# Running the tail of the expert block loop under runtime conditions, from a block count taken in the plan stage

A Trainium2 kernel in Tile, reviewed for correctness before it was run.

## The reference

~~~python
import numpy as np
import jax
import jax.numpy as jnp
def _softmax(x, axis=-1):
    return jax.nn.softmax(x, axis=axis)
def _gelu(x):
    return jax.nn.gelu(x, approximate=True)
def _silu(x):
    return jax.nn.silu(x)
def _sigmoid(x):
    return jax.nn.sigmoid(x)
def _layernorm(x, axis=-1, eps=1e-05):
    m = jnp.mean(x, axis=axis, keepdims=True)
    v = jnp.var(x, axis=axis, keepdims=True)
    return (x - m) / jnp.sqrt(v + eps)
def _scatter_add(tgt, idx, src, axis=0):
    return tgt.at[idx].add(src)
def _segment_sum(src, seg, n):
    return jax.ops.segment_sum(src, seg, n)
kernel_name = 'mk_adaln_ffn_d2_seqx_r2_8f540e'
def setup_inputs(seed: int=0):
    np.random.seed(seed)
    _w = jnp.asarray
    def _rec_inputs():
        import jax
        import jax.numpy as jnp
        _rk = jax.random.key(seed)
        x = -0.000125 + 0.9999 * jax.random.normal(jax.random.fold_in(_rk, 1), (4, 1024, 1024), jnp.float32)
        _lenS = 1024 - jax.random.randint(jax.random.fold_in(_rk, 7), (4,), 0, max(1, 1024 // 4) + 1, jnp.int32)
        _lenS2 = 1024 - jax.random.randint(jax.random.fold_in(_rk, 8), (4,), 0, max(1, 1024 // 4) + 1, jnp.int32)
        fside_BxSxS_0 = -1.52775e-05 + 0.999936 * jax.random.normal(jax.random.fold_in(_rk, 11), (4, 1024, 1024), jnp.float32)
        cond_512 = -5.03954e-05 + 1.00559 * jax.random.normal(jax.random.fold_in(_rk, 12), (4, 256), jnp.float32)
        return (x, fside_BxSxS_0, cond_512)
    x, fside_BxSxS_0, cond_512 = _rec_inputs()
    def _L0_cond_setup():
        import jax, jax.numpy as jnp
        from jax import lax
        import numpy as np
        B, T, C, TD = (8, 1024, 1024, 256)
        def _bi_wkv(r, k, v, w, u, time_emb):
            tf = jax.nn.sigmoid(jnp.sum(time_emb, axis=-1))[:, None, None]
            decay = jnp.exp(-jnp.exp(w.astype(jnp.float32)))[None, :] * (0.5 + 0.5 * tf[:, :, 0])
            kf = k.astype(jnp.float32)
            vf = v.astype(jnp.float32)
            ek = jnp.exp(jnp.minimum(kf, 30.0))
            ekv = ek * vf
            def step(carry, x):
                a, b = carry
                ekv_t, ek_t = x
                a = a * decay + ekv_t
                b = b * decay + ek_t
                return ((a, b), (a, b))
            ekv_t = jnp.swapaxes(ekv, 0, 1)
            ek_t = jnp.swapaxes(ek, 0, 1)
            init = (jnp.zeros_like(decay), jnp.zeros_like(decay))
            _, (nf, df) = lax.scan(step, init, (ekv_t, ek_t))
            _, (nb, db) = lax.scan(step, init, (ekv_t, ek_t), reverse=True)
            nf = jnp.swapaxes(nf, 0, 1)
            df = jnp.swapaxes(df, 0, 1)
            nb = jnp.swapaxes(nb, 0, 1)
            db = jnp.swapaxes(db, 0, 1)
            euk = jnp.exp(jnp.minimum(u.astype(jnp.float32)[None, None, :] + kf, 30.0))
            num = nf + nb - ekv + euk * vf
            den = df + db - ek + euk
            base = jax.nn.sigmoid(r.astype(jnp.float32)) * (num / jnp.maximum(den, 1e-08))
            out = base * (0.8 + 0.2 * tf)
            return out.astype(r.dtype)
        key = jax.random.key(seed)
        ks = jax.random.split(key, 6)
        return {'r': jax.random.normal(ks[0], (B, T, C), dtype=jnp.float32), 'k': jax.random.normal(ks[1], (B, T, C), dtype=jnp.float32), 'v': jax.random.normal(ks[2], (B, T, C), dtype=jnp.float32), 'w': jax.random.normal(ks[3], (C,), dtype=jnp.float32), 'u': jax.random.normal(ks[4], (C,), dtype=jnp.float32), 'time_emb': jax.random.normal(ks[5], (B, TD), dtype=jnp.float32)}
    _L0_cond_all = _L0_cond_setup()
    _L0_cond_in = {k: v for k, v in _L0_cond_all.items() if k in ('w', 'u')}
    del _L0_cond_all
    def _L0_ffn_setup():
        import jax, jax.numpy as jnp
        import numpy as np
        key = jax.random.key(seed)
        k1, k2, k3, k4 = jax.random.split(key, 4)
        B, S, D_IN, D_OUT = (4, 2048, 1024, 1024)
        x = jax.random.normal(k1, (B, S, D_IN), dtype=jnp.float32)
        weight = jax.random.normal(k2, (D_OUT, D_IN), dtype=jnp.float32) * 0.02
        scale_weight = jax.random.uniform(k3, (D_OUT,), dtype=jnp.float32, minval=0.5, maxval=1.5)
        bias = jax.random.normal(k4, (D_OUT,), dtype=jnp.float32) * 0.02
        return {'x': x, 'weight': weight, 'scale_weight': scale_weight, 'bias': bias}
    _L0_ffn_all = _L0_ffn_setup()
    _L0_ffn_in = {k: v for k, v in _L0_ffn_all.items() if k in ('weight', 'scale_weight', 'bias')}
    del _L0_ffn_all
    def _L1_cond_setup():
        import jax, jax.numpy as jnp
        from jax import lax
        import numpy as np
        B, T, C, TD = (8, 1024, 1024, 256)
        def _bi_wkv(r, k, v, w, u, time_emb):
            tf = jax.nn.sigmoid(jnp.sum(time_emb, axis=-1))[:, None, None]
            decay = jnp.exp(-jnp.exp(w.astype(jnp.float32)))[None, :] * (0.5 + 0.5 * tf[:, :, 0])
            kf = k.astype(jnp.float32)
            vf = v.astype(jnp.float32)
            ek = jnp.exp(jnp.minimum(kf, 30.0))
            ekv = ek * vf
            def step(carry, x):
                a, b = carry
                ekv_t, ek_t = x
                a = a * decay + ekv_t
                b = b * decay + ek_t
                return ((a, b), (a, b))
            ekv_t = jnp.swapaxes(ekv, 0, 1)
            ek_t = jnp.swapaxes(ek, 0, 1)
            init = (jnp.zeros_like(decay), jnp.zeros_like(decay))
            _, (nf, df) = lax.scan(step, init, (ekv_t, ek_t))
            _, (nb, db) = lax.scan(step, init, (ekv_t, ek_t), reverse=True)
            nf = jnp.swapaxes(nf, 0, 1)
            df = jnp.swapaxes(df, 0, 1)
            nb = jnp.swapaxes(nb, 0, 1)
            db = jnp.swapaxes(db, 0, 1)
            euk = jnp.exp(jnp.minimum(u.astype(jnp.float32)[None, None, :] + kf, 30.0))
            num = nf + nb - ekv + euk * vf
            den = df + db - ek + euk
            base = jax.nn.sigmoid(r.astype(jnp.float32)) * (num / jnp.maximum(den, 1e-08))
            out = base * (0.8 + 0.2 * tf)
            return out.astype(r.dtype)
        key = jax.random.key(seed)
        ks = jax.random.split(key, 6)
        return {'r': jax.random.normal(ks[0], (B, T, C), dtype=jnp.float32), 'k': jax.random.normal(ks[1], (B, T, C), dtype=jnp.float32), 'v': jax.random.normal(ks[2], (B, T, C), dtype=jnp.float32), 'w': jax.random.normal(ks[3], (C,), dtype=jnp.float32), 'u': jax.random.normal(ks[4], (C,), dtype=jnp.float32), 'time_emb': jax.random.normal(ks[5], (B, TD), dtype=jnp.float32)}
    _L1_cond_all = _L1_cond_setup()
    _L1_cond_in = {k: v for k, v in _L1_cond_all.items() if k in ('w', 'u')}
    del _L1_cond_all
    def _L1_ffn_setup():
        import jax, jax.numpy as jnp
        import numpy as np
        from jax import lax
        H = 1024
        I = 512
        E = 32
        K = 4
        SH_I = 1024
        EPS = 1e-06
        def _rmsnorm(x, w, eps=EPS):
            var = jnp.mean(jnp.square(x.astype(jnp.float32)), axis=-1, keepdims=True)
            return (x * lax.rsqrt(var + eps)).astype(x.dtype) * w
        key = jax.random.key(seed)
        ks = jax.random.split(key, 8)
        s = lambda d: 1.0 / np.sqrt(d)
        return {'x': jax.random.normal(ks[0], (2, 1024, H), jnp.float32), 'norm_w': jnp.ones((H,), jnp.float32), 'router_w': jax.random.normal(ks[1], (E, H), jnp.float32) * s(H), 'w1': jax.random.normal(ks[2], (E, H, 2 * I), jnp.float32) * s(H), 'w2': jax.random.normal(ks[3], (E, I, H), jnp.float32) * s(I), 'sg': jax.random.normal(ks[4], (H, SH_I), jnp.float32) * s(H), 'su': jax.random.normal(ks[5], (H, SH_I), jnp.float32) * s(H), 'sd': jax.random.normal(ks[6], (SH_I, H), jnp.float32) * s(SH_I)}
    _L1_ffn_all = _L1_ffn_setup()
    _L1_ffn_in = {k: v for k, v in _L1_ffn_all.items() if k in ('norm_w', 'router_w', 'w1', 'w2', 'sg', 'su', 'sd')}
    del _L1_ffn_all
    return {'x': x, 'fside_BxSxS_0': fside_BxSxS_0, 'cond_512': cond_512, 'L0_cond_w': _L0_cond_in['w'], 'L0_cond_u': _L0_cond_in['u'], 'L0_ffn_weight': _L0_ffn_in['weight'], 'L0_ffn_scale_weight': _L0_ffn_in['scale_weight'], 'L0_ffn_bias': _L0_ffn_in['bias'], 'L1_cond_w': _L1_cond_in['w'], 'L1_cond_u': _L1_cond_in['u'], 'L1_ffn_norm_w': _L1_ffn_in['norm_w'], 'L1_ffn_router_w': _L1_ffn_in['router_w'], 'L1_ffn_w1': _L1_ffn_in['w1'], 'L1_ffn_w2': _L1_ffn_in['w2'], 'L1_ffn_sg': _L1_ffn_in['sg'], 'L1_ffn_su': _L1_ffn_in['su'], 'L1_ffn_sd': _L1_ffn_in['sd']}
def reference(x, fside_BxSxS_0, cond_512, L0_cond_w, L0_cond_u, L0_ffn_weight, L0_ffn_scale_weight, L0_ffn_bias, L1_cond_w, L1_cond_u, L1_ffn_norm_w, L1_ffn_router_w, L1_ffn_w1, L1_ffn_w2, L1_ffn_sg, L1_ffn_su, L1_ffn_sd):
    import jax
    import jax.numpy as jnp
    def _L0_cond_ref(r, k, v, w, u, time_emb):
        import jax, jax.numpy as jnp
        from jax import lax
        import numpy as np
        B, T, C, TD = (8, 1024, 1024, 256)
        def _bi_wkv(r, k, v, w, u, time_emb):
            tf = jax.nn.sigmoid(jnp.sum(time_emb, axis=-1))[:, None, None]
            decay = jnp.exp(-jnp.exp(w.astype(jnp.float32)))[None, :] * (0.5 + 0.5 * tf[:, :, 0])
            kf = k.astype(jnp.float32)
            vf = v.astype(jnp.float32)
            ek = jnp.exp(jnp.minimum(kf, 30.0))
            ekv = ek * vf
            def step(carry, x):
                a, b = carry
                ekv_t, ek_t = x
                a = a * decay + ekv_t
                b = b * decay + ek_t
                return ((a, b), (a, b))
            ekv_t = jnp.swapaxes(ekv, 0, 1)
            ek_t = jnp.swapaxes(ek, 0, 1)
            init = (jnp.zeros_like(decay), jnp.zeros_like(decay))
            _, (nf, df) = lax.scan(step, init, (ekv_t, ek_t))
            _, (nb, db) = lax.scan(step, init, (ekv_t, ek_t), reverse=True)
            nf = jnp.swapaxes(nf, 0, 1)
            df = jnp.swapaxes(df, 0, 1)
            nb = jnp.swapaxes(nb, 0, 1)
            db = jnp.swapaxes(db, 0, 1)
            euk = jnp.exp(jnp.minimum(u.astype(jnp.float32)[None, None, :] + kf, 30.0))
            num = nf + nb - ekv + euk * vf
            den = df + db - ek + euk
            base = jax.nn.sigmoid(r.astype(jnp.float32)) * (num / jnp.maximum(den, 1e-08))
            out = base * (0.8 + 0.2 * tf)
            return out.astype(r.dtype)
        return _bi_wkv(r, k, v, w, u, time_emb)
    def _L0_ffn_ref(x, weight, scale_weight, bias):
        import jax, jax.numpy as jnp
        import numpy as np
        w = weight * scale_weight[:, None]
        out = jnp.einsum('bsi,oi->bso', x, w) + bias
        return out
    def _L1_cond_ref(r, k, v, w, u, time_emb):
        import jax, jax.numpy as jnp
        from jax import lax
        import numpy as np
        B, T, C, TD = (8, 1024, 1024, 256)
        def _bi_wkv(r, k, v, w, u, time_emb):
            tf = jax.nn.sigmoid(jnp.sum(time_emb, axis=-1))[:, None, None]
            decay = jnp.exp(-jnp.exp(w.astype(jnp.float32)))[None, :] * (0.5 + 0.5 * tf[:, :, 0])
            kf = k.astype(jnp.float32)
            vf = v.astype(jnp.float32)
            ek = jnp.exp(jnp.minimum(kf, 30.0))
            ekv = ek * vf
            def step(carry, x):
                a, b = carry
                ekv_t, ek_t = x
                a = a * decay + ekv_t
                b = b * decay + ek_t
                return ((a, b), (a, b))
            ekv_t = jnp.swapaxes(ekv, 0, 1)
            ek_t = jnp.swapaxes(ek, 0, 1)
            init = (jnp.zeros_like(decay), jnp.zeros_like(decay))
            _, (nf, df) = lax.scan(step, init, (ekv_t, ek_t))
            _, (nb, db) = lax.scan(step, init, (ekv_t, ek_t), reverse=True)
            nf = jnp.swapaxes(nf, 0, 1)
            df = jnp.swapaxes(df, 0, 1)
            nb = jnp.swapaxes(nb, 0, 1)
            db = jnp.swapaxes(db, 0, 1)
            euk = jnp.exp(jnp.minimum(u.astype(jnp.float32)[None, None, :] + kf, 30.0))
            num = nf + nb - ekv + euk * vf
            den = df + db - ek + euk
            base = jax.nn.sigmoid(r.astype(jnp.float32)) * (num / jnp.maximum(den, 1e-08))
            out = base * (0.8 + 0.2 * tf)
            return out.astype(r.dtype)
        return _bi_wkv(r, k, v, w, u, time_emb)
    def _L1_ffn_ref(x, norm_w, router_w, w1, w2, sg, su, sd):
        import jax, jax.numpy as jnp
        import numpy as np
        from jax import lax
        H = 1024
        I = 512
        E = 32
        K = 4
        SH_I = 1024
        EPS = 1e-06
        def _rmsnorm(x, w, eps=EPS):
            var = jnp.mean(jnp.square(x.astype(jnp.float32)), axis=-1, keepdims=True)
            return (x * lax.rsqrt(var + eps)).astype(x.dtype) * w
        B, S, _ = x.shape
        residual = x
        h = _rmsnorm(x, norm_w)
        flat = h.reshape(-1, H)
        T = flat.shape[0]
        logits = flat.astype(jnp.float32) @ router_w.T
        scores = jax.nn.softmax(logits, axis=-1)
        topk_w, topk_ids = lax.top_k(scores, K)
        topk_w = topk_w / jnp.sum(topk_w, axis=-1, keepdims=True)
        ids = topk_ids.reshape(-1)
        sort_idx = jnp.argsort(ids)
        tok_idx = sort_idx // K
        xs = jnp.take(flat, tok_idx, axis=0)
        group_sizes = jnp.bincount(ids, length=E).astype(jnp.int32)
        gu = lax.ragged_dot(xs, w1, group_sizes)
        g, u = jnp.split(gu, 2, axis=-1)
        act = jax.nn.silu(g) * u
        ys = lax.ragged_dot(act, w2, group_sizes)
        y = jnp.zeros((T * K, H), ys.dtype).at[sort_idx].set(ys)
        routed = jnp.sum(y.reshape(T, K, H) * topk_w[..., None].astype(ys.dtype), axis=1)
        shared = jax.nn.silu(flat @ sg) * (flat @ su) @ sd
        out = residual + (routed + shared).reshape(B, S, H)
        return out
    x = x + _L0_ffn_ref(_L0_cond_ref(x, fside_BxSxS_0, fside_BxSxS_0, L0_cond_w, L0_cond_u, cond_512), L0_ffn_weight, L0_ffn_scale_weight, L0_ffn_bias)
    x = x + _L1_ffn_ref(_L1_cond_ref(x, fside_BxSxS_0, fside_BxSxS_0, L1_cond_w, L1_cond_u, cond_512), L1_ffn_norm_w, L1_ffn_router_w, L1_ffn_w1, L1_ffn_w2, L1_ffn_sg, L1_ffn_su, L1_ffn_sd)
    return x
_drawn_inputs = setup_inputs
def setup_inputs(seed=0):
    import zlib
    import numpy as np
    out = dict(_drawn_inputs(seed))
    spreads = {'L1_ffn_norm_w': (1.0, 0.2)}
    factors = {}
    for name, (base, spread) in spreads.items():
        noise = np.random.default_rng([zlib.crc32(name.encode()), seed]).standard_normal(out[name].shape)
        drawn = base * np.exp(spread * noise) if base else spread * noise
        out[name] = jnp.asarray(drawn.astype(out[name].dtype))
    for name, factor in factors.items():
        out[name] = (out[name] * factor).astype(out[name].dtype)
    return out
~~~

## The kernel before

This version passed the check below.

~~~python
from contextlib import ExitStack
import concourse.bass as bass
import concourse.tile as tile
from concourse import mybir
from concourse.masks import make_identity
from concourse._compat import with_exitstack
FP = mybir.dt.float32
I32 = mybir.dt.int32
U32 = mybir.dt.uint32
AF = mybir.ActivationFunctionType
ALU = mybir.AluOpType
AX = mybir.AxisListType
PSUM = bass.MemoryType.PSUM
DRAM = bass.MemoryType.DRAM
SP = mybir.EngineType.SP
PE = mybir.EngineType.PE
P = 128
CH = 512
BLK = 128
NSLOT = 3
TOPK = 4
EPS = 1e-6
E30 = float.fromhex("0x1.37047090f8b1ep+43")
@with_exitstack
def kernel_body(
    ctx: ExitStack,
    tc: tile.TileContext,
    xT: bass.AP,
    fT: bass.AP,
    cond: bass.AP,
    vecs: dict,
    w0: bass.AP,
    rw: bass.AP,
    w1: bass.AP,
    w2: bass.AP,
    sg: bass.AP,
    su: bass.AP,
    sd: bass.AP,
    out: bass.AP,
):
    nc = tc.nc
    B, C, T = xT.shape
    TD = cond.shape[1]
    E = w1.shape[0]
    I = w2.shape[1]
    SI = sg.shape[1]
    NT = B * T
    NC = C // P
    NI = I // P
    NSI = SI // P
    NTT = NT // P
    NCH = T // CH
    NB = (NT * TOPK) // BLK + E - 1
    BPE = NT // BLK
    NG = -(-NB // P)
    assert BLK == P and I == 512 and E * BPE * BLK < 1 << 24
    const = ctx.enter_context(tc.tile_pool(name="const", bufs=1))
    dram = ctx.enter_context(tc.tile_pool(name="dram", bufs=1, space=DRAM))
    hT_d = dram.tile([NC, P, NT], FP, name="hT_d")
    resT_d = dram.tile([NC, P, NT], FP, name="resT_d")
    baseT_d = dram.tile([NC, P, NT], FP, name="baseT_d")
    h_d = dram.tile([NT, C], FP, name="h_d")
    slots_d = dram.tile([E * BPE * BLK, 1], I32, name="slots_d")
    ys_d = dram.tile([NB * BLK, C], FP, name="ys_d")
    ident = const.tile([P, P], FP, name="ident")
    make_identity(nc, ident)
    ones = const.tile([P, P], FP, name="ones")
    nc.gpsimd.memset(ones, 1.0)
    before = const.tile([P, P], FP, name="before")
    nc.gpsimd.memset(before, 1.0)
    nc.gpsimd.affine_select(
        out=before, in_=before, pattern=[[1, P]], compare_op=ALU.is_gt, fill=0.0, base=0, channel_multiplier=-1
    )
    iota_i = const.tile([P, E], I32, name="iota_i")
    nc.gpsimd.iota(iota_i, pattern=[[1, E]], base=0, channel_multiplier=0)
    iota_e = const.tile([P, E], FP, name="iota_e")
    nc.vector.tensor_copy(iota_e, iota_i)
    thr_i = const.tile([P, BPE], I32, name="thr_i")
    nc.gpsimd.iota(thr_i, pattern=[[BLK, BPE]], base=0, channel_multiplier=0)
    thr = const.tile([P, BPE], FP, name="thr")
    nc.vector.tensor_copy(thr, thr_i)
    part_i = const.tile([P, 1], I32, name="part_i")
    nc.gpsimd.iota(part_i, pattern=[[0, 1]], base=0, channel_multiplier=1)
    part = const.tile([P, 1], FP, name="part")
    nc.vector.tensor_copy(part, part_i)
    tok = const.tile([P, NTT], I32, name="tok")
    nc.gpsimd.iota(tok, pattern=[[P, NTT]], base=0, channel_multiplier=1)
    eps_c = const.tile([P, 1], FP, name="eps_c")
    nc.vector.memset(eps_c, EPS)
    tiny = const.tile([P, 1], FP, name="tiny")
    nc.vector.memset(tiny, 1e-8)
    ntiny = const.tile([P, 1], FP, name="ntiny")
    nc.vector.memset(ntiny, -1e-8)
    with tc.tile_pool(name="empty", bufs=1) as pz:
        zeros = pz.tile([P, E * BPE * BLK // P], I32, name="zeros")
        nc.vector.memset(zeros, 0)
        nc.sync.dma_start(out=slots_d.rearrange("(p f) o -> p (f o)", p=P), in_=zeros)
    v = {}
    for name, ap in vecs.items():
        v[name] = const.tile([P, NC], FP, name=f"v_{name}")
        nc.sync.dma_start(out=v[name], in_=ap)
    rw_sb = const.tile([P, NC, E], FP, name="rw_sb")
    nc.sync.dma_start(out=rw_sb, in_=rw)
    tf = const.tile([P, B], FP, name="tf")
    with tc.tile_pool(name="cond", bufs=1) as pz:
        cond_sb = pz.tile([P, B, TD], FP, name="cond_sb")
        nc.sync.dma_start(out=cond_sb, in_=cond.rearrange("(o b) t -> o b t", o=1).to_broadcast([P, B, TD]))
        nc.vector.reduce_sum(tf, cond_sb, axis=AX.X)
    nc.scalar.activation(tf, tf, AF.Sigmoid)
    half = const.tile([P, B], FP, name="half")
    nc.vector.tensor_scalar(half, tf, 0.5, 0.5, ALU.mult, ALU.add)
    nosc = const.tile([P, B], FP, name="nosc")
    nc.vector.tensor_scalar(nosc, tf, -0.2, -0.8, ALU.mult, ALU.add)
    decay, rest = [], []
    for L in range(2):
        ew = const.tile([P, NC], FP, name=f"ew{L}")
        nc.scalar.activation(ew, v[f"w{L}"], AF.Exp)
        nc.scalar.activation(ew, ew, AF.Exp, scale=-1.0)
        d = const.tile([P, NC, B], FP, name=f"decay{L}")
        for ct in range(NC):
            nc.vector.tensor_scalar(d[:, ct, :], half, ew[:, ct : ct + 1], None, ALU.mult)
        decay.append(d)
        q = const.tile([P, NC, B], FP, name=f"rest{L}")
        nc.vector.tensor_scalar(q, d, -1.0, 1.0, ALU.mult, ALU.add)
        nc.vector.scalar_tensor_tensor(q, d, 1.0, q, ALU.add, ALU.mult)
        rest.append(q)
    wts = const.tile([P, NTT, TOPK], FP, name="wts")
    ids = const.tile([P, NTT, TOPK], FP, name="ids")
    rank = const.tile([P, NTT, TOPK], FP, name="rank")
    seen = const.tile([P, E], FP, name="seen")
    nc.vector.memset(seen, 0.0)
    def shared(q, ph, pa, pw, pr, ps):
        cols = bass.ts(q, CH)
        hT = ph.tile([P, NC, CH], FP, name="hT")
        nc.sync.dma_start(out=hT, in_=hT_d[:, :, cols].rearrange("k p t -> p k t"))
        act = pa.tile([P, NSI, CH], FP, name="sact")
        for f in range(NSI):
            gu = []
            for w in (sg, su):
                wt = pw.tile([P, NC, P], FP, name="wpc")
                nc.sync.dma_start(out=wt, in_=w[:, bass.ts(f, P)].rearrange("(k p) f -> p k f", p=P))
                mm = ps.tile([P, CH], FP, name="mm")
                for kt in range(NC):
                    nc.tensor.matmul(mm, lhsT=wt[:, kt, :], rhs=hT[:, kt, :], start=(kt == 0), stop=(kt == NC - 1))
                gu.append(mm)
            nc.scalar.activation(act[:, f, :], gu[0], AF.Silu)
            nc.vector.tensor_tensor(act[:, f, :], act[:, f, :], gu[1], ALU.mult)
        for ct in range(NC):
            wt = pw.tile([P, NSI, P], FP, name="wpc")
            nc.sync.dma_start(out=wt, in_=sd[:, bass.ts(ct, P)].rearrange("(k p) f -> p k f", p=P))
            r = pr.tile([P, CH], FP, name="rT")
            nc.sync.dma_start(out=r, in_=resT_d[ct, :, cols])
            mm = ps.tile([P, CH], FP, name="mm")
            for f in range(NSI):
                nc.tensor.matmul(mm, lhsT=wt[:, f, :], rhs=act[:, f, :], start=(f == 0), stop=(f == NSI - 1))
            nc.vector.scalar_tensor_tensor(r, mm, v["b0"][:, ct : ct + 1], r, ALU.add, ALU.add)
            nc.sync.dma_start(out=baseT_d[ct, :, cols], in_=r)
    late = ExitStack()
    ph = late.enter_context(tc.tile_pool(name="ph", bufs=1))
    pa = late.enter_context(tc.tile_pool(name="pa", bufs=1))
    pw = late.enter_context(tc.tile_pool(name="pw", bufs=3))
    pr = late.enter_context(tc.tile_pool(name="pr", bufs=3))
    ps_mm = late.enter_context(tc.tile_pool(name="ps_mm", bufs=3, space=PSUM))
    with ExitStack() as a:
        def right(name, bufs):
            return a.enter_context(tc.tile_pool(name=name, bufs=bufs, side="right"))
        px = right("px", 3)
        pc0 = right("pc0", NC + 1)
        pc1 = right("pc1", NC + 1)
        p2 = right("p2", 2)
        p1 = right("p1", 1)
        pch = right("pch", 2)
        psm = right("psm", 2)
        ps_tr = a.enter_context(tc.tile_pool(name="ps_tr", bufs=3, space=PSUM))
        ps_sm = a.enter_context(tc.tile_pool(name="ps_sm", bufs=1, space=PSUM))
        def mix_in(b, ct):
            k = p2.tile([P, T], FP, name="k")
            nc.sync.dma_start(out=k, in_=fT[b, bass.ts(ct, P), :])
            ek = p1.tile([P, T], FP, name="ek")
            nc.vector.tensor_scalar(ek, k, 30.0, None, ALU.min)
            nc.scalar.activation(ek, ek, AF.Exp)
            ekv = p1.tile([P, T], FP, name="ekv")
            nc.gpsimd.tensor_tensor(ekv, ek, k, ALU.mult)
            return k, ek, ekv
        def forth(L, b, ct, ek, ekv):
            dk = decay[L][:, ct, b : b + 1]
            by = dk.to_broadcast([P, T])
            fg = p2.tile([P, 2, T], FP, name="fg")
            nc.vector.tensor_tensor_scan(fg[:, 0, :], by, ek, 0.0, ALU.mult, ALU.add)
            nc.vector.tensor_tensor_scan(fg[:, 1, :], by, ekv, 0.0, ALU.mult, ALU.add)
            tail = p2.tile([P, 2], FP, name="tail")
            nc.scalar.activation(tail, fg[:, :, T - 1], AF.Copy, scale=dk)
            nc.scalar.activation(
                fg.rearrange("p a t -> p (a t)"),
                fg.rearrange("p a t -> p (a t)"),
                AF.Copy,
                scale=rest[L][:, ct, b : b + 1],
            )
            return fg, tail
        def back(L, b, ct, k, fg, tail, base):
            by = decay[L][:, ct, b : b + 1].to_broadcast([P, T])
            for n in range(2):
                nc.vector.tensor_tensor_scan(
                    fg[:, n, ::-1], by, fg[:, n, ::-1], tail[:, n : n + 1], ALU.mult, ALU.add
                )
            den, num = fg[:, 0, :], fg[:, 1, :]
            euk = p1.tile([P, T], FP, name="euk")
            nc.scalar.activation(euk, k, AF.Exp, bias=v[f"u{L}"][:, ct : ct + 1])
            nc.vector.scalar_tensor_tensor(den, euk, E30, den, ALU.min, ALU.add)
            nc.vector.scalar_tensor_tensor(euk, euk, E30, k, ALU.min, ALU.mult)
            nc.gpsimd.tensor_tensor(num, num, euk, ALU.add)
            r = p2.tile([P, T], FP, name="r")
            nc.scalar.activation(r, den, AF.Relu, bias=ntiny)
            nc.scalar.activation(r, r, AF.Ln, bias=tiny)
            nc.scalar.activation(r, r, AF.Exp, scale=-1.0)
            nc.gpsimd.tensor_tensor(num, num, r, ALU.mult)
            nc.vector.scalar_tensor_tensor(den, den, 1e-8, r, ALU.max, ALU.mult)
            nc.vector.scalar_tensor_tensor(base, den, 2.0, num, ALU.subtract, ALU.mult)
        def gate0(b, ct, c0):
            x = px.tile([P, T], FP, name="x")
            nc.sync.dma_start(out=x, in_=xT[b, bass.ts(ct, P), :])
            nc.scalar.activation(x, x, AF.Sigmoid)
            nc.vector.scalar_tensor_tensor(c0, c0, nosc[:, b : b + 1], x, ALU.mult, ALU.mult)
        def mixers(b):
            c0s = []
            c1s = []
            for ct in range(NC):
                c0s.append(pc0.tile([P, T], FP, name="c0"))
                k, ek, ekv = mix_in(b, ct)
                fg0, tail0 = forth(0, b, ct, ek, ekv)
                if b > 0:
                    c1s.append(pc1.tile([P, T], FP, name="c1"))
                    fg1, tail1 = forth(1, b, ct, ek, ekv)
                back(0, b, ct, k, fg0, tail0, c0s[ct])
                gate0(b, ct, c0s[ct])
                if b > 0:
                    back(1, b, ct, k, fg1, tail1, c1s[ct])
            if b == 0:
                for ct in range(NC):
                    c1s.append(pc1.tile([P, T], FP, name="c1"))
                    k, ek, ekv = mix_in(b, ct)
                    fg1, tail1 = forth(1, b, ct, ek, ekv)
                    back(1, b, ct, k, fg1, tail1, c1s[ct])
            return c0s, c1s
        def route(i, hs, cols):
            lg_ps = ps_sm.tile([P, E], FP, name="lg_ps")
            for ct in range(NC):
                nc.tensor.matmul(lg_ps, lhsT=hs[ct][:, cols], rhs=rw_sb[:, ct, :], start=(ct == 0), stop=(ct == NC - 1))
            lg = psm.tile([P, E], FP, name="lg")
            nc.vector.tensor_copy(lg, lg_ps)
            top = psm.tile([P, 8], FP, name="top")
            nc.vector.max(out=top, in_=lg)
            at = psm.tile([P, 8], U32, name="at")
            nc.vector.max_index(out=at, in_max=top, in_values=lg)
            nc.vector.tensor_copy(ids[:, i, :], at[:, 0:TOPK])
            neg = psm.tile([P, 1], FP, name="neg")
            nc.vector.tensor_scalar(neg, top[:, 0:1], -1.0, None, ALU.mult)
            ex = psm.tile([P, TOPK], FP, name="ex")
            nc.scalar.activation(ex, top[:, 0:TOPK], AF.Exp, bias=neg)
            sm = psm.tile([P, 1], FP, name="sm")
            nc.vector.reduce_sum(sm, ex, axis=AX.X)
            nc.vector.reciprocal(sm, sm)
            nc.vector.tensor_scalar(wts[:, i, :], ex, sm, None, ALU.mult)
            hot = psm.tile([P, TOPK, E], FP, name="hot")
            for j in range(TOPK):
                nc.vector.tensor_scalar(hot[:, j, :], iota_e, ids[:, i, j : j + 1], None, ALU.is_equal)
            chose = psm.tile([P, E], FP, name="chose")
            nc.vector.tensor_reduce(chose, hot.rearrange("p j e -> p e j"), AX.X, ALU.add)
            rk_ps = ps_sm.tile([P, E], FP, name="rk_ps")
            nc.tensor.matmul(rk_ps, lhsT=before, rhs=chose, start=True, stop=False)
            nc.tensor.matmul(rk_ps, lhsT=ones, rhs=seen, start=False, stop=True)
            rk = psm.tile([P, E], FP, name="rk")
            nc.vector.tensor_copy(rk, rk_ps)
            nc.vector.tensor_tensor(seen, seen, chose, ALU.add)
            for j in range(TOPK):
                nc.vector.tensor_tensor(hot[:, j, :], hot[:, j, :], rk, ALU.mult)
            nc.vector.tensor_reduce(rank[:, i, :], hot, AX.X, ALU.add)
            sl = psm.tile([P, TOPK], FP, name="sl")
            nc.vector.scalar_tensor_tensor(
                sl, ids[:, i, :], float(BPE * BLK), rank[:, i, :], ALU.mult, ALU.add
            )
            sl_i = psm.tile([P, TOPK], I32, name="sl_i")
            nc.vector.tensor_copy(sl_i, sl)
            for j in range(TOPK):
                nc.gpsimd.indirect_dma_start(
                    out=slots_d,
                    out_offset=bass.IndirectOffsetOnAxis(ap=sl_i[:, j : j + 1], axis=0),
                    in_=tok[:, i : i + 1],
                    in_offset=None,
                )
        for b in range(B):
            c0s, c1s = mixers(b)
            for ot in range(NC):
                w0t = pw.tile([P, NC, P], FP, name="wpc")
                nc.sync.dma_start(out=w0t, in_=w0[ot])
                x = px.tile([P, T], FP, name="x")
                nc.sync.dma_start(out=x, in_=xT[b, bass.ts(ot, P), :])
                c1 = c1s[ot]
                for n in range(NCH):
                    cols = bass.ts(n, CH)
                    mm = ps_mm.tile([P, CH], FP, name="mm")
                    for it in range(NC):
                        nc.tensor.matmul(
                            mm, lhsT=w0t[:, it, :], rhs=c0s[it][:, cols], start=(it == 0), stop=(it == NC - 1)
                        )
                    nc.vector.scalar_tensor_tensor(
                        x[:, cols], mm, v["s0"][:, ot : ot + 1], x[:, cols], ALU.mult, ALU.add
                    )
                    y = pch.tile([P, CH], FP, name="y")
                    nc.scalar.activation(y, x[:, cols], AF.Sigmoid, bias=v["b0"][:, ot : ot + 1])
                    nc.vector.scalar_tensor_tensor(
                        c1[:, cols], c1[:, cols], nosc[:, b : b + 1], y, ALU.mult, ALU.mult
                    )
                nc.gpsimd.tensor_tensor(x, x, c1, ALU.add)
                nc.sync.dma_start(out=resT_d[ot, :, bass.ts(b, T)], in_=x)
            for n in range(NCH):
                cols = bass.ts(n, CH)
                ss = ps_tr.tile([P, CH], FP, name="tr")
                for ct in range(NC):
                    sq = pch.tile([P, CH], FP, name="sq")
                    nc.scalar.activation(sq, c1s[ct][:, cols], AF.Square)
                    nc.tensor.matmul(ss, lhsT=ones, rhs=sq, start=(ct == 0), stop=(ct == NC - 1))
                rs = p1.tile([P, CH], FP, name="rs")
                nc.scalar.activation(rs, ss, AF.Sqrt, bias=eps_c, scale=1.0 / C)
                nc.vector.reciprocal(rs, rs)
                for ct in range(NC):
                    h = c1s[ct][:, cols]
                    nc.vector.scalar_tensor_tensor(h, h, v["nw"][:, ct : ct + 1], rs, ALU.mult, ALU.mult)
                    nc.sync.dma_start(out=hT_d[ct, :, bass.ds(b * T + n * CH, CH)], in_=h)
                for t in range(CH // P):
                    i = (b * T + n * CH) // P + t
                    tcols = bass.ds(n * CH + t * P, P)
                    for q in range(C // 512):
                        hr = pch.tile([P, 512], FP, name="hr")
                        tr = ps_tr.tile([P, 512], FP, name="tr")
                        for j in range(4):
                            nc.tensor.transpose(tr[:, bass.ts(j, P)], c1s[4 * q + j][:, tcols], ident)
                        nc.scalar.copy(hr, tr)
                        nc.sync.dma_start(out=h_d[bass.ts(i, P), bass.ts(q, 512)], in_=hr)
                    route(i, c1s, tcols)
            if b < B - 1:
                shared(NCH * b, ph, pa, pw, pr, ps_mm)
                if b < B - 2:
                    shared(NCH * b + 1, ph, pa, pw, pr, ps_mm)
    lists = ctx.enter_context(tc.tile_pool(name="lists", bufs=1, side="right"))
    pos = lists.tile([P, NTT, TOPK], I32, name="pos")
    tokens = lists.tile([P, NG, P], I32, name="tokens")
    experts = lists.tile([1, NG, P], I32, name="experts")
    places = lists.tile([1, NG, P], I32, name="places")
    begins = lists.tile([1, NG, P], I32, name="begins")
    with tc.tile_pool(name="plan", bufs=1, side="right") as pl, tc.tile_pool(name="ps_pl", bufs=1, space=PSUM) as ps_pl:
        cnt_ps = ps_pl.tile([P, E], FP, name="cnt_ps")
        nc.tensor.matmul(cnt_ps, lhsT=ones, rhs=seen, start=True, stop=True)
        cnt = pl.tile([P, E], FP, name="cnt")
        nc.vector.tensor_copy(cnt, cnt_ps)
        more = pl.tile([P, E, BPE], FP, name="more")
        for m in range(BPE):
            nc.vector.tensor_scalar(more[:, :, m], cnt, thr[:, m : m + 1], None, ALU.is_gt)
        nblk = pl.tile([P, E], FP, name="nblk")
        nc.vector.tensor_reduce(nblk, more, AX.X, ALU.add)
        upto = pl.tile([P, E], FP, name="upto")
        nc.vector.tensor_tensor_scan(upto, ones[:, :E], nblk, 0.0, ALU.mult, ALU.add)
        first = pl.tile([P, E], FP, name="first")
        nc.vector.tensor_tensor(first, upto, nblk, ALU.subtract)
        used = pl.tile([P, E], FP, name="used")
        nc.vector.tensor_scalar(used, nblk, 0.0, None, ALU.is_gt)
        nth = pl.tile([P, E], FP, name="nth")
        nc.vector.tensor_tensor_scan(nth, ones[:, :E], used, 0.0, ALU.mult, ALU.add)
        nc.vector.tensor_tensor(nth, nth, used, ALU.subtract)
        wraps = pl.tile([P, E, E // NSLOT], FP, name="wraps")
        for m in range(E // NSLOT):
            nc.vector.tensor_scalar(wraps[:, :, m], nth, float(NSLOT * (m + 1)), None, ALU.is_ge)
        place = pl.tile([P, E], FP, name="place")
        nc.vector.tensor_reduce(place, wraps, AX.X, ALU.add)
        nc.vector.scalar_tensor_tensor(place, place, -float(NSLOT), nth, ALU.mult, ALU.add)
        for g in range(NG):
            num = pl.tile([P, 1], FP, name="num")
            nc.vector.tensor_scalar(num, part, float(g * P), None, ALU.add)
            past = pl.tile([P, E], FP, name="past")
            nc.vector.tensor_scalar(past, upto, num, None, ALU.is_le)
            info = pl.tile([P, 3], FP, name="info")
            be = info[:, 0:1]
            nc.vector.reduce_sum(be, past, axis=AX.X)
            live = pl.tile([P, 1], FP, name="live")
            nc.vector.tensor_scalar(live, be, float(E), None, ALU.is_lt)
            nc.vector.tensor_scalar(be, be, float(E - 1), None, ALU.min)
            hote = pl.tile([P, E], FP, name="hote")
            nc.vector.tensor_scalar(hote, iota_e, be, None, ALU.is_equal)
            nc.vector.tensor_tensor(hote, hote, place, ALU.mult)
            nc.vector.reduce_sum(info[:, 1:2], hote, axis=AX.X)
            nc.vector.tensor_tensor(past, past, nblk, ALU.mult)
            bi = pl.tile([P, 1], FP, name="bi")
            nc.vector.reduce_sum(bi, past, axis=AX.X)
            nc.vector.tensor_tensor(bi, num, bi, ALU.subtract)
            nc.vector.scalar_tensor_tensor(info[:, 2:3], bi, 0.0, live, ALU.is_equal, ALU.mult)
            nc.vector.tensor_scalar(bi, bi, float(BPE - 1), None, ALU.min)
            row = pl.tile([P, 1], FP, name="row")
            nc.vector.scalar_tensor_tensor(row, be, float(BPE), bi, ALU.mult, ALU.add)
            row_i = pl.tile([P, 1], I32, name="row_i")
            nc.vector.tensor_copy(row_i, row)
            for c, to in enumerate((experts, places, begins)):
                be_ps = ps_pl.tile([1, P], FP, name="be_ps")
                nc.tensor.matmul(be_ps, lhsT=info[:, c : c + 1], rhs=ident, start=True, stop=True)
                nc.vector.tensor_copy(to[:, g, :], be_ps)
            got = pl.tile([P, BLK], I32, name="got")
            nc.gpsimd.indirect_dma_start(
                out=got,
                out_offset=None,
                in_=slots_d.rearrange("(r s) o -> r (s o)", s=BLK),
                in_offset=bass.IndirectOffsetOnAxis(ap=row_i, axis=0),
            )
            got_f = pl.tile([P, BLK], FP, name="got_f")
            nc.vector.tensor_copy(got_f, got)
            tk_ps = ps_pl.tile([P, P], FP, name="tk_ps")
            nc.tensor.transpose(tk_ps, got_f, ident)
            nc.vector.tensor_copy(tokens[:, g, :], tk_ps)
        where = pl.tile([P, NTT * TOPK, E], FP, name="where")
        ids_f = ids.rearrange("p i j -> p (i j)")
        rank_f = rank.rearrange("p i j -> p (i j)")
        for e in range(E):
            nc.vector.tensor_scalar(where[:, :, e], ids_f, float(e), first[:, e : e + 1], ALU.is_equal, ALU.mult)
        start = pl.tile([P, NTT * TOPK], FP, name="start")
        nc.vector.tensor_reduce(start, where, AX.X, ALU.add)
        nc.vector.scalar_tensor_tensor(start, start, float(BLK), rank_f, ALU.mult, ALU.add)
        nc.vector.tensor_copy(pos.rearrange("p i j -> p (i j)"), start)
    with ExitStack() as m:
        pwt = m.enter_context(tc.tile_pool(name="pwt", bufs=1, side="right"))
        wt1 = pwt.tile([P, NSLOT, NC, 2 * I], FP, name="wt1")
        wt2 = pwt.tile([P, NSLOT, NI, C], FP, name="wt2")
        matmuls = {}
        def number(table, j, engine, most):
            return nc.values_load(
                table[0:1, j // P, j % P : j % P + 1],
                engines=[engine],
                min_val=0,
                max_val=most,
                skip_runtime_bounds_check_because="worked out above from counts, and held to that range",
            )
        def load_weights(j):
            e = number(experts, j, SP, E - 1)
            at = number(places, j, SP, NSLOT - 1)
            first_of = number(begins, j, SP, 1)
            for to, of in ((wt1, w1), (wt2, w2)):
                k = to.shape[2]
                d = nc.sync.dma_start(
                    out=to[:, bass.ds(at, 1)].rearrange("p s k f -> p (s k) f"),
                    in_=of[bass.ds(e, 1)].rearrange("e (k p) f -> p (e k) f", p=P),
                    cond=first_of,
                )
                for before in (j - 1, j - 2):
                    for mm in matmuls.get(before, ()):
                        tc.declare_no_dep(d.ins, mm, reason="another place than that of the two blocks before")
        load_weights(0)
        load_weights(1)
        shared(NCH * (B - 2) + 1, ph, pa, pw, pr, ps_mm)
        late.close()
        phs = m.enter_context(tc.tile_pool(name="phs", bufs=3))
        pxt = m.enter_context(tc.tile_pool(name="pxt", bufs=2))
        pact = m.enter_context(tc.tile_pool(name="pact", bufs=2))
        pyo = m.enter_context(tc.tile_pool(name="pyo", bufs=3))
        ps_t = m.enter_context(tc.tile_pool(name="ps_t", bufs=2, space=PSUM))
        ps_g = m.enter_context(tc.tile_pool(name="ps_g", bufs=2, space=PSUM))
        ps_y = m.enter_context(tc.tile_pool(name="ps_y", bufs=1, space=PSUM))
        def gather(j):
            hs = phs.tile([P, C], FP, name="hs")
            nc.gpsimd.indirect_dma_start(
                out=hs,
                out_offset=None,
                in_=h_d,
                in_offset=bass.IndirectOffsetOnAxis(ap=tokens[:, j // P, j % P : j % P + 1], axis=0),
            )
            return hs
        def turn(hs):
            hsT = pxt.tile([P, NC, P], FP, name="hsT")
            for q in range(NC // 4):
                tr = ps_t.tile([P, 4, P], FP, name="tr")
                for r in range(4):
                    nc.tensor.transpose(tr[:, r, :], hs[:, bass.ts(4 * q + r, P)], ident)
                nc.vector.tensor_copy(hsT[:, 4 * q : 4 * q + 4, :], tr)
            return hsT
        def up(j, hsT):
            at = number(places, j, PE, NSLOT - 1)
            g_ps = ps_g.tile([P, I], FP, name="g_ps")
            u_ps = ps_g.tile([P, I], FP, name="u_ps")
            mms = matmuls.setdefault(j, [])
            for n, to in ((0, g_ps), (1, u_ps)):
                for kt in range(NC):
                    mm = nc.tensor.matmul(
                        to,
                        lhsT=hsT[:, kt, :],
                        rhs=wt1[:, bass.ds(at, 1), kt, bass.ts(n, I)].rearrange("p s f -> p (s f)"),
                        start=(kt == 0),
                        stop=(kt == NC - 1),
                    )
                    mms.append(mm.ins)
            act = pact.tile([P, I], FP, name="act")
            nc.scalar.activation(act, g_ps, AF.Silu)
            nc.vector.tensor_tensor(act, act, u_ps, ALU.mult)
            return at, act
        def turn_act(act):
            actT = pact.tile([P, NI, P], FP, name="actT")
            tr = ps_t.tile([P, 4, P], FP, name="tr")
            for f in range(NI):
                nc.tensor.transpose(tr[:, f, :], act[:, bass.ts(f, P)], ident)
            nc.vector.tensor_copy(actT, tr)
            return actT
        def down(j, at, actT):
            y = pyo.tile([P, C], FP, name="y")
            for q in range(C // 512):
                y_ps = ps_y.tile([P, 512], FP, name=f"y_ps{q}")
                for f in range(NI):
                    mm = nc.tensor.matmul(
                        y_ps,
                        lhsT=actT[:, f, :],
                        rhs=wt2[:, bass.ds(at, 1), f, bass.ts(q, 512)].rearrange("p s f -> p (s f)"),
                        start=(f == 0),
                        stop=(f == NI - 1),
                    )
                    matmuls[j].append(mm.ins)
                if q % 2 == 0:
                    nc.scalar.copy(y[:, bass.ts(q, 512)], y_ps)
                else:
                    nc.vector.tensor_copy(y[:, bass.ts(q, 512)], y_ps)
            nc.scalar.dma_start(out=ys_d[bass.ts(j, P), :], in_=y)
        hs = {0: gather(0), 1: gather(1)}
        hsT = turn(hs.pop(0))
        held = None
        for j in range(NB):
            if j + 2 < NB:
                hs[j + 2] = gather(j + 2)
            at, act = up(j, hsT)
            if held:
                down(*held)
            held = (j, at, turn_act(act))
            if j + 1 < NB:
                hsT = turn(hs.pop(j + 1))
            if j + 2 < NB:
                load_weights(j + 2)
        down(*held)
    with ExitStack() as m:
        ph = m.enter_context(tc.tile_pool(name="ph2", bufs=2))
        pa = m.enter_context(tc.tile_pool(name="pa2", bufs=2))
        pw = m.enter_context(tc.tile_pool(name="pw2", bufs=6))
        pr = m.enter_context(tc.tile_pool(name="pr2", bufs=3))
        pb = m.enter_context(tc.tile_pool(name="pb", bufs=3))
        py = m.enter_context(tc.tile_pool(name="py", bufs=2 * TOPK))
        po = m.enter_context(tc.tile_pool(name="po", bufs=3))
        ps_mm = m.enter_context(tc.tile_pool(name="ps_m2", bufs=4, space=PSUM))
        ps_o = m.enter_context(tc.tile_pool(name="ps_o", bufs=2, space=PSUM))
        def total(i):
            bT = pb.tile([P, NC, P], FP, name="bT")
            nc.sync.dma_start(out=bT, in_=baseT_d[:, :, bass.ts(i, P)].rearrange("k p t -> p k t"))
            o_ps = ps_o.tile([P, C], FP, name="o_ps")
            for ct in range(NC):
                nc.tensor.transpose(o_ps[:, bass.ts(ct, P)], bT[:, ct, :], ident)
            o = po.tile([P, C], FP, name="o")
            for j in range(TOPK):
                y = py.tile([P, C], FP, name="yk")
                nc.gpsimd.indirect_dma_start(
                    out=y,
                    out_offset=None,
                    in_=ys_d,
                    in_offset=bass.IndirectOffsetOnAxis(ap=pos[:, i, j : j + 1], axis=0),
                )
                nc.vector.scalar_tensor_tensor(
                    o, y, wts[:, i, j : j + 1], o_ps if j == 0 else o, ALU.mult, ALU.add
                )
            nc.sync.dma_start(out=out[bass.ts(i, P), :], in_=o)
        last = NT // CH - 1
        shared(last - 1, ph, pa, pw, pr, ps_mm)
        for i in range((last - 1) * CH // P):
            total(i)
        shared(last, ph, pa, pw, pr, ps_mm)
        for i in range((last - 1) * CH // P, NTT):
            total(i)
_VECS = {
    "w0": "L0_cond_w",
    "u0": "L0_cond_u",
    "s0": "L0_ffn_scale_weight",
    "b0": "L0_ffn_bias",
    "w1": "L1_cond_w",
    "u1": "L1_cond_u",
    "nw": "L1_ffn_norm_w",
}
def kernel(**inputs):
    import numpy as np
    import concourse.bacc as bacc
    from concourse.bass_utils import run_bass_kernel_spmd
    a = {k: np.asarray(x) for k, x in inputs.items()}
    B, T, C = a["x"].shape
    NC = C // P
    def whole(x):
        return np.ascontiguousarray(x)
    arrays = {
        "xT": whole(a["x"].transpose(0, 2, 1)),
        "fT": whole(a["fside_BxSxS_0"].transpose(0, 2, 1)),
        "cond": whole(a["cond_512"]),
        "w0": whole(a["L0_ffn_weight"].reshape(NC, P, NC, P).transpose(0, 3, 2, 1)),
        "rw": whole(a["L1_ffn_router_w"].T.reshape(NC, P, -1).transpose(1, 0, 2)),
        "w1": whole(a["L1_ffn_w1"]),
        "w2": whole(a["L1_ffn_w2"]),
        "sg": whole(a["L1_ffn_sg"]),
        "su": whole(a["L1_ffn_su"]),
        "sd": whole(a["L1_ffn_sd"]),
    }
    for short, name in _VECS.items():
        arrays[f"v_{short}"] = whole(a[name].reshape(NC, P).T)
    nc = bacc.Bacc("TRN2", target_bir_lowering=False, num_devices=1)
    aps = {
        k: nc.dram_tensor(f"in_{k}", x.shape, mybir.dt.from_np(x.dtype), kind="ExternalInput").ap()
        for k, x in arrays.items()
    }
    out = nc.dram_tensor("out_0", (B * T, C), FP, kind="ExternalOutput").ap()
    with tile.TileContext(nc) as tc:
        kernel_body(
            tc,
            *(aps[k] for k in ("xT", "fT", "cond")),
            {s: aps[f"v_{s}"] for s in _VECS},
            *(aps[k] for k in ("w0", "rw", "w1", "w2", "sg", "su", "sd")),
            out,
        )
    r = run_bass_kernel_spmd(nc, [{f"in_{k}": x for k, x in arrays.items()}], core_ids=[0])
    return r.results[0]["out_0"].reshape(B, T, C)
~~~

## The change

The expert phase is built for the worst case of 159 blocks of 128 slots, though the routing usually fills about 144. The change copies the real block count out of the plan into `many`. It runs the first 144 blocks unconditionally and puts the remaining 15 into `tc.If` groups of up to four that are skipped when the count does not reach them. The software pipeline (gather two ahead, weights two ahead, down projection one behind) becomes a function `blocks(lo, hi)` that drains the held block at each group's end.

~~~diff
--- before.py
+++ after.py
@@ -347,8 +347,9 @@
     tokens = lists.tile([P, NG, P], I32, name="tokens")
     experts = lists.tile([1, NG, P], I32, name="experts")
     places = lists.tile([1, NG, P], I32, name="places")
     begins = lists.tile([1, NG, P], I32, name="begins")
+    many = lists.tile([1, 1], I32, name="many")
     with tc.tile_pool(name="plan", bufs=1, side="right") as pl, tc.tile_pool(name="ps_pl", bufs=1, space=PSUM) as ps_pl:
         cnt_ps = ps_pl.tile([P, E], FP, name="cnt_ps")
         nc.tensor.matmul(cnt_ps, lhsT=ones, rhs=seen, start=True, stop=True)
         cnt = pl.tile([P, E], FP, name="cnt")
@@ -359,8 +360,9 @@
         nblk = pl.tile([P, E], FP, name="nblk")
         nc.vector.tensor_reduce(nblk, more, AX.X, ALU.add)
         upto = pl.tile([P, E], FP, name="upto")
         nc.vector.tensor_tensor_scan(upto, ones[:, :E], nblk, 0.0, ALU.mult, ALU.add)
+        nc.vector.tensor_copy(many, upto[0:1, E - 1 : E])
         first = pl.tile([P, E], FP, name="first")
         nc.vector.tensor_tensor(first, upto, nblk, ALU.subtract)
         used = pl.tile([P, E], FP, name="used")
         nc.vector.tensor_scalar(used, nblk, 0.0, None, ALU.is_gt)
@@ -522,22 +524,34 @@
                 else:
                     nc.vector.tensor_copy(y[:, bass.ts(q, 512)], y_ps)
             nc.scalar.dma_start(out=ys_d[bass.ts(j, P), :], in_=y)
         hs = {0: gather(0), 1: gather(1)}
-        hsT = turn(hs.pop(0))
-        held = None
-        for j in range(NB):
-            if j + 2 < NB:
-                hs[j + 2] = gather(j + 2)
-            at, act = up(j, hsT)
-            if held:
-                down(*held)
-            held = (j, at, turn_act(act))
-            if j + 1 < NB:
-                hsT = turn(hs.pop(j + 1))
-            if j + 2 < NB:
-                load_weights(j + 2)
-        down(*held)
+        def blocks(lo, hi):
+            hsT = turn(hs.pop(lo))
+            held = None
+            for j in range(lo, hi):
+                if j + 2 < NB:
+                    hs[j + 2] = gather(j + 2)
+                at, act = up(j, hsT)
+                if held:
+                    down(*held)
+                held = (j, at, turn_act(act))
+                if j + 1 < hi:
+                    hsT = turn(hs.pop(j + 1))
+                if j + 2 < NB:
+                    load_weights(j + 2)
+            down(*held)
+        whole = (NT * TOPK) // BLK + E // 2
+        blocks(0, whole)
+        n = nc.values_load(
+            many[0:1, 0:1],
+            min_val=0,
+            max_val=NB,
+            skip_runtime_bounds_check_because="a sum of counts, held to that range",
+        )
+        for lo in range(whole, NB, 4):
+            with tc.If(n > lo):
+                blocks(lo, min(lo + 4, NB))
     with ExitStack() as m:
         ph = m.enter_context(tc.tile_pool(name="ph2", bufs=2))
         pa = m.enter_context(tc.tile_pool(name="pa2", bufs=2))
         pw = m.enter_context(tc.tile_pool(name="pw2", bufs=6))
~~~

## The check

The check is the build for the chip, then a run in the instruction-level simulator with its race detector on. The run must end, and the outputs must be finite and agree with the reference within bounds. The ways it can end:

A. it passes
B. a data race: two accesses to the same memory (SBUF, PSUM or DRAM) that nothing orders, a PSUM bank conflict among them
C. a semaphore race: a wait that different increments can meet, or an increment or clear that is not ordered with a wait and can change what the wait sees
D. deadlock or hang: instructions wait on each other for ever, whether the build finds the cycle, the simulator stops, or the run times out
E. NaN or inf turns up in an output or on the way
F. wrong values: finite, but they differ from the reference by more than the check allows
G. a read of memory that was never written or still holds another tile's data, or an access out of bounds
H. the build refuses the kernel: no space, an operand or instruction that the hardware rules do not allow, or a check of the builder such as low-precision accumulation
I. the chip stops the program with an error

## The review, before the run

**Sizes.** NT = 4096, E = 32, NB = 128 + 31 = 159 and `whole` = 144. The groups are 144–147, 148–151, 152–155 and 156–158. `min(lo + 4, NB)` closes the last one.

**Count.** `many` takes `upto[0:1, E - 1 : E]`, the inclusive scan of the blocks per expert. The value is a small exact integer in fp32, so the int32 copy is exact. It lies in the `lists` pool, which outlives `plan`. `values_load` names no engine list; every engine needs the value to branch, and it is taken that the default covers them all.

**Rows never written.** Skipped blocks leave rows of `ys_d` unwritten. `pos` is `first[e] * 128 + rank`, and `first[e] + rank // 128 < upto[e] <= n`, so `total` gathers only rows below `n * 128`. If n ≤ 144, the plain run covers them. Otherwise every group with `lo < n` runs. A group that runs past n computes dead blocks exactly as before: expert 31, `begins` 0, token index in range.

**Pipeline over the seams.**
- At j = 142 and 143 the plain run gathers 144 and 145 and loads their weights.
- The first group turns 144, gathers 146 onward, and at j = 147 leaves 148 and 149 gathered with weights loaded.
- The second group uses those only if n > 148, which implies n > 144, so no taken group lacks its inputs.
- The last group gathers only 158.
- `held` is flushed by `down(*held)` inside each call, so the PE register `at` never crosses a branch.

**Weights.** `load_weights(j + 2)` drops its order only against matmuls of j + 1 and j. At that trace point j + 1 has none, and those of j are in the same body. A load with `begins` = 1 goes to place nth mod 3. Blocks j and j + 1 hold at most the two preceding used experts, so the three places differ. Matmuls of j − 1 and earlier keep their tracked dependency. The flush puts `down(hi - 1)` after `load_weights(hi + 1)`, the same relative order as before.

**Space.** At the tightest point, SBUF per partition holds roughly:
- const: 5.9 KB
- late pools: 51.2 KB
- lists: 4.6 KB
- `pwt`: 147.5 KB

That is about 209.2 KB against the roughly 208 KiB (213 KB) that the Trainium skill's SBUF page gives as usable. `many` adds a few dozen bytes. PSUM is unchanged: 2 + 4 + 2 banks.

**Slots.** `phs` has three. On entry to a group two hold gathered tiles, and the group's first gather takes the third. The next gather needs the slot freed by `turn(hs.pop(lo))` in the same body. Every other rotating tile lives and dies inside one call.

**Least trust.** The `hs` tiles cross condition boundaries. 144 and 145 are written outside and last read inside a branch; 148 and 149 are written in one branch and read in the next. If a release were held back until after the branch, gather 147 would find no slot and the build would report a deadlock.

Skipped branches must also leave every semaphore at the value later waits expect, the DMA ones included. If the first group is taken and the second skipped, the unread gathers of 148 and 149 must finish before `ph2` reuses that memory. A release that depends on every accessor, the gather itself included, covers this. All waits here are generated; the kernel sets none by hand.

**Numerics.** Arithmetic per block is unchanged.

Chances: A 0.62, B 0.06, C 0.05, D 0.11, E 0.01, F 0.03, G 0.04, H 0.07, I 0.01.

Forecast: A

## The result

The version deadlocked.

~~~text
DeadlockException: Deadlock detected!
Tile hs_18602 (needed by I-18605, InstDMACopy from kernel.py::468) is waiting for a slot of tag 'hs' (without tag= or offset=, a tile's tag is its name) of pool 'phs' (bufs=3); all of that tag's slots are held by hs_18229, hs_18302, hs_18529.
If the tiles on a line above must be live at the same time, raise bufs= for their tag or give some of them another tag.
  line 628, in kernel: with tile.TileContext(nc) as tc:
~~~

## The repair

A later version passed the same check. Against the failing version:

~~~diff
--- before.py
+++ after.py
@@ -524,12 +524,12 @@
                 else:
                     nc.vector.tensor_copy(y[:, bass.ts(q, 512)], y_ps)
             nc.scalar.dma_start(out=ys_d[bass.ts(j, P), :], in_=y)
-        hs = {0: gather(0), 1: gather(1)}
         def blocks(lo, hi):
+            hs = {j: gather(j) for j in range(lo, lo + 2)}
             hsT = turn(hs.pop(lo))
             held = None
             for j in range(lo, hi):
-                if j + 2 < NB:
+                if j + 2 < hi:
                     hs[j + 2] = gather(j + 2)
                 at, act = up(j, hsT)
                 if held:
~~~

## Which parts matter

Each of these was run through the same check:

- only the part of the repair at lines 527 to 529 (from `hs = {0: gather(0), 1: gather(1)}`) of the failing version: passed the check

## Why

**The fault.** `phs` has `bufs=3`, and the change lets `hs` tiles live across the edge of a runtime branch. `hs = {0: gather(0), 1: gather(1)}` stands outside `blocks`. `if j + 2 < NB:` makes each call but the last gather two blocks beyond its own end. `hsT = turn(hs.pop(lo))` then reads the first of those tiles in the next call, which stands inside `with tc.If(n > lo):`.

**Code order around the first group (blocks 144 to 147):**
1. Trips 142 and 143 of the plain run gather 144 and 145.
2. The `If` begins. Its head turns 144, and trip 144 turns 145.
3. Trips 144 to 147 gather 146, 147, 148 and 149. Blocks 146 and 147 are turned inside the group.
4. The `If` ends. Tile 148 is first read by `turn` at the head of the second group.

**Who waits for whom.** Suppose the readers inside the group had freed tiles 144 and 145. Then three slots would suffice: 147, 148 and 149 would follow 144, 145 and 146. The build found all three slots held, so the reads inside the branch did not return those two slots there. The natural reading is that a tile written outside the `If` is released only after it, since the skipped path must release it too.

That leaves one slot inside the group. Tiles 146 and 147 pass through it, because their readers are in the same body, and 148 takes it next. The gather of 149 precedes the reader of 148 in code order, and that reader is beyond the end of the `If`. An `If` is scheduled as a discrete unit, so neither that reader nor the late releases can come before the gather. The gather waits for ever.

**The numbers.** The holders and the waiter are 73, 227 and 73 apart. Assume one counter that runs in code order, with a full trip taking 73. Between the gathers of 145 and 148 lie a last trip with one extra `down`, a first trip without `down`, and a full trip. That is 3 × 73 = 219, plus 8 left over for the count load and the `If`. Holders 144, 145, 148 and waiter 149 therefore fit. The same pattern recurs one group later, but the first group meets the condition first. Shifting every number back by one also fits the spacing, but 143 and 147 are read in the body that gathers them.

**The repair.** `hs = {j: gather(j) for j in range(lo, lo + 2)}` inside `blocks`, with the outer line removed, gives each call its own tiles. No `hs` tile is then written on one side of a seam and read on the other. This part alone passed, so it is the cure. With it alone, the look-ahead gathers at a seam still happen, but nobody reads them and they can be released in the body that made them.

`if j + 2 < hi:` only drops those wasted gathers and was not needed for the pass. The repair cures the fault rather than silencing the check. Its price is that each group starts by waiting for its own first gather.

**Not settled.** No output shows the release rule itself; it is inferred from the message and the partial run. Raising `bufs` to 4 should also give 148 and 149 a slot each (not run).

## On a chip

The fault stops the build, so no program from this version reaches a chip to do harm. This rests on the tool message, which is raised from `with tile.TileContext(nc) as tc:` and concerns slots being assigned; nothing shown says what a hand-synchronised version would do.

## The review in hindsight

The review named the cause and then chose another letter. Under "Least trust" it says that `hs` tiles cross condition boundaries and that "If a release were held back until after the branch, gather 147 would find no slot and the build would report a deadlock." It gave D 0.11 and forecast A.

The step that went wrong is in "Slots": "The next gather needs the slot freed by `turn(hs.pop(lo))` in the same body." It assumes without checking that a reader inside a branch returns the slot of a tile written before the branch. The branch can be skipped, and the slot must come back on that path as well. That was a reason to try the count with tiles 144 and 145 held for the whole group, leaving one slot of three.

Its own conditional also named too early a gather. Tile 147 can follow 146 through the last slot, because `turn` of 146 is in the same body. The gather that cannot go on is 149, since the reader of 148 is in the next group. Counting tiles gathered in a body but read after it would have led there.

Its remark that every other rotating tile lives and dies inside one call is supported by the partial run, which changed only the `hs` handling and passed.

## What to carry to other kernels

When a software-pipelined loop is cut into runtime-conditional groups, list every rotating tile written on one side of a seam and read on the other. Count those written before the branch as held for all of it, and those read after it as held to its end, then compare all that are held at once, the body's own tiles included, with `bufs`. One form that avoids this crossing is to start the prefetch anew inside each group, so that every rotating tile is written and last read in the same body; the partial run shows that this alone was enough to pass the check here.
